# A change to a kernel

A Trainium2 kernel in raw Bass. Each change is traced through the code before it is run; then its result is given, and at the end why.

## The inputs

From the reference program:

~~~python
kernel_name = 'mk_dlrm_tower_d1_rec_r8_147a77'
~~~

The reference program's inputs, by name, type and shape:

~~~text
dense_ctx: float32 [512, 16]
ids: int32 [512, 16]
tbl_0: float32 [1250, 256]
tbl_1: float32 [1250, 256]
tbl_2: float32 [12500, 256]
tbl_3: float32 [1000, 256]
tbl_4: float32 [12500, 256]
tbl_5: float32 [1250, 256]
tbl_6: float32 [12500, 256]
tbl_7: float32 [1000, 256]
tbl_8: float32 [1250, 256]
tbl_9: float32 [1250, 256]
tbl_10: float32 [1250, 256]
tbl_11: float32 [12500, 256]
tbl_12: float32 [12500, 256]
tbl_13: float32 [1250, 256]
tbl_14: float32 [12500, 256]
tbl_15: float32 [12500, 256]
W_top1: float32 [64, 512]
b_top1: float32 [512]
W_top2: float32 [512, 256]
b_top2: float32 [256]
W_top3: float32 [256, 1]
L0_rec_Ws: float32 [3, 16, 256]
L0_rec_bs: float32 [3, 16]
~~~

## The kernel

This version passes the check below. Parts that the changes do not touch are left out, as marked.

~~~python
from contextlib import ExitStack
import numpy as np
import concourse.bass as bass
from concourse import mybir
F32 = mybir.dt.float32
I32 = mybir.dt.int32
ACT = mybir.ActivationFunctionType
AX = mybir.AxisListType
ALU = mybir.AluOpType
B, F, E = 512, 16, 256
P = 128
GB = P // F
NT = 4
UB = NT * GB
NU = B // UB
NV = 2
# ... lines 17 to 19 left out
NQ = 2
HB = UB // NQ
HC = P
CB = 2
SB = NQ * CB
NJ = 4
TR = P // NJ
PAIRS = F * (F - 1) // 2
COLS = PAIRS + F
YC = CB * COLS
NS = NU + 1
H1, H2 = 512, 256
HC1, HC2 = H1 // P, H2 // P
ROWS = 96
KROWS = ROWS + F + 1
VOCAB = [1250, 1250, 12500, 1000, 12500, 1250, 12500, 1000, 1250, 1250, 1250, 12500, 12500, 1250,
# ... lines 36 to 42 stand in the diff
DVE_SUMS = [(NU - 2, 0), (NU - 1, 1), (NU, 1)]
ACT_SUMS = STAGES[:STAGES.index((NU - 4, 0))] + [
# ... lines 45 to 61 stand in the diff
            return ctx.enter_context(nc.sbuf_tensor(name, shape, dt))
        def pb(name, shape):
            return ctx.enter_context(nc.psum_tensor(name, shape, F32))
        def sem(name):
            return ctx.enter_context(nc.semaphore(name))
        ids_sb = sb("ids_sb", [P, B // GB], I32)
        vocab_sb = sb("vocab_sb", [P, 3])
        idf = sb("idf", [P, B // GB])
        idw = sb("idw", [P, B // GB])
        idx = sb("idx", [P, B // GB], I32)
        X = sb("X", [P, NV, NT, E])
        XT = sb("XT", [P, NV, NQ, NC, HC])
        PR = sb("PR", [P, 2, NQ, NC, GB, COLS])
# ... lines 75 to 87 stand in the diff
        b0row_sb = sb("b0row_sb", [1, TR])
        minus_half = sb("minus_half", [1, CB * F])
        bias_sb = sb("bias_sb", [P, 3])
        floor_sb = sb("floor_sb", [P, 3])
        lifted_sb = sb("lifted_sb", [P, 3])
        bias2 = sb("bias2", [P, 1])
        w1_sb = sb("w1_sb", [KROWS, H1])
        w2_sb = sb("w2_sb", [P, HC1, H2])
# ... lines 96 to 103 stand in the diff
        YD = pb("YD", [P, 512])
        ZB = pb("ZB", [P, 512])
        zb = ZB[:, 0:2 * SB * F].rearrange("q (b g) -> q b g", g=F)
        mask_g_ps = ZB[:, P:P + F]
        ids_in = sem("ids_in")
        vocab_in = sem("vocab_in")
# ... lines 110 to 113 left out
        weights_in = sem("weights_in")
        dense_in = sem("dense_in")
# ... lines 116 to 119 left out
        minus_half_ready = sem("minus_half_ready")
        gathered = [[sem(f"gathered{v}{q}") for q in range(NQ)] for v in range(NV)]
# ... lines 122 to 126 left out
        u_ready = sem("u_ready")
        u_read = sem("u_read")
        y_ready = sem("y_ready")
        z0_ready = sem("z0_ready")
        mask_ready = sem("mask_ready")
        zx_ready = sem("zx_ready")
        zb_ready = sem("zb_ready")
        prod_ready = sem("prod_ready")
        act_summed = sem("act_summed")
        dve_summed = sem("dve_summed")
        pool_step = sem("pool_step")
# ... lines 138 to 144 stand in the diff
        output = sem("output")
# ... lines 146 to 153 stand in the diff
            if not isinstance(value, int) or value > 0:
                eng.wait_ge(s, value)
        def halves_filled(n):
            return NQ * (n + 1)
        def dve_done(n, h=NQ - 1):
            if isinstance(n, int) and n <= 0:
# ... lines 160 to 166 stand in the diff
            return STAGES.index(half) + 1 + (STAGES.index(half) > STAGES.index((NU - 1, 0))) + part
        def piece(s, part=None):
            return NU - 1 + PIECES.index((s, part)) if isinstance(s, int) and s >= NU - 2 else s + 1
        def piece_blocks(s, part=None):
            return PIECE_BLOCKS[PIECES.index((s, part))] if s >= NU - 2 else stage_blocks(s)
        def wait_sums(eng, half):
            if half in ACT_SUMS:
                eng.wait_ge(act_summed, ACT_SUMS.index(half) + 1)
            if half in DVE_SUMS:
                eng.wait_ge(dve_summed, DVE_SUMS.index(half) + 1)
            if half in FOLDS:
                eng.wait_ge(fold_summed, FOLDS.index(half) + 1)
# ... lines 179 to 192 stand in the diff
            if isinstance(s, int) and s >= NU - 2 and part != 1:
                return T_bank[0][0][:, 0:P].rearrange("q (b g) -> q b g", g=F)
# ... lines 195 to 225 stand in the diff
            sp.dma_start(ids_sb[:], ids).then_inc(ids_in, 16)
            sp.dma_start(ident_sb[:], ident).then_inc(ident_in, 16)
            sp.dma_start(bias_sb[:], bias).then_inc(bias_in, 16)
            for tile, src in ((w1l_sb, w1l), (w2l_sb, w2l), (w0_sb, w0), (mask_g_sb, mask_g),
                              (b0row_sb, b0row)):
                sp.dma_start(tile[:], src).then_inc(consts_in, 16)
# ... lines 232 to 249 stand in the diff
            pr = pr[:, :, first:first + F // 2 * h].rearrange("q n (k f g) -> q n k f g", f=h, g=h)
            if (f0, f1) == (0, h):
                pr = pr.rearrange("q n k f g -> q n k (f g)")
            else:
                pr = pr[:, :, 0, f0:f1, :]
# ... lines 255 to 257 left out
            return eng.tensor_tensor(pr, x0.broadcast_to(shape), x1.broadcast_to(shape), ALU.mult)
        def views(n, qs):
            if len(qs) == NQ:
                return (PR[:, n % 2, :, :, :, :].rearrange("q h c b s -> q (h c b) s"),
                        T[:, n % 2, :, :, :].rearrange("q h c n -> q (h c n)"),
                        XT[:, n % NV, :, :, :].rearrange("q h c n -> q (h c n)"))
            h = qs[0]
            return (PR[:, n % 2, h, :, :, :].rearrange("q c b s -> q (c b) s"),
                    T[:, n % 2, h, :, :].rearrange("q c n -> q (c n)"),
                    XT[:, n % NV, h, :, :].rearrange("q c n -> q (c n)"))
        @block.gpsimd
        def _(pool):
            def gather(n):
                wait(pool, transposed, halves_filled(n - NV))
                for g in range(NT):
                    pool.indirect_dma_start(
                        out=X[:, n % NV, g, :], out_offset=None, in_=table,
                        in_offset=bass.IndirectOffsetOnAxis(
                            ap=idx[:, NT * n + g:NT * n + g + 1], axis=0),
                    ).then_inc(gathered[n % NV][g // 2], 16)
# ... lines 278 to 286 stand in the diff
                    pr, _, x = views(n, qs)
                    multiply(nc.gpsimd, pr, x, x, (8, 0, pool_rows(n))).then_inc(pool_products, 1)
                if n < NU - 2:
                    gather(n + 2)
            pool.wait_ge(bias_in, 16)
            step = 0
            for s, l in FOLDS:
                b0 = act_share((s, l))
                q = prod[:, s % NPR, SB * l + b0:SB * (l + 1), :, :].rearrange("q b f g -> q b (f g)")
                if (s, l) == FOLDS[0]:
                    pool.wait_ge(prod_ready, outer_done((s, l)))
                    pool.tensor_scalar(q, q, bias_sb[:, l + 1:l + 2], 0.0, ALU.add, ALU.max)\
                        .then_inc(pool_step, 1)
                    step += 1
                    pool.wait_ge(pool_step, step)
                else:
                    pool.wait_ge(relu_ready, FOLDS.index((s, l)))
                pool.tensor_tensor(q[:, :, 0:P], q[:, :, 0:P], q[:, :, P:2 * P], ALU.add)\
                    .then_inc(pool_step, 1)
                step += 1
                pool.wait_ge(pool_step, step)
                pool.tensor_tensor(q[:, :, 0:P // 2], q[:, :, 0:P // 2], q[:, :, P // 2:P], ALU.add)\
                    .then_inc(folded, 1)
        @block.scalar
        def _(act):
            def fill(n, qs=(0, 1)):
                act.wait_ge(transposed, NQ * n + qs[-1] + 1)
                wait(act, dve_products, dve_done(n - NV))
                wait(act, pool_products, pool_done(n - NV))
                wait(act, u_ready, n - NV + 1)
                _, t, x = views(n, qs)
                act.activation(x, t, ACT.Copy).then_inc(xt_ready, len(qs))
            def square(n):
                wait(act, y_ready, 2 * (n - 1))
                act.wait_ge(xt_ready, halves_filled(n))
                pr, _, x = views(n, (0, 1))
                act.activation(pr[:, :, PAIRS:COLS], x.rearrange("q (n f) -> q n f", f=F), ACT.Square,
                               scale=ROOT_HALF).then_inc(squared, 1)
            def read_u(n, ls=(0, 1)):
                at = n * P
                if n == NU - 1:
                    l = ls[0]
                    act.wait_ge(u_ready, NU + l)
                    at += 3 * SB * F * l
                    act.activation(U[:, at:at + SB * F], u_psum(n, l), ACT.Copy).then_inc(u_read, 1)
                    return
                act.wait_ge(u_ready, n + 1 + (n == NU - 2))
                act.activation(U[:, at:at + 3 * P].rearrange("q (k w) -> q k w", k=2)[:, :, 0:SB * F],
                               YD[:, 0:P].rearrange("q (k w) -> q k w", k=2), ACT.Copy)\
                    .then_inc(u_read, 1)
            def sum_y(n, h):
                act.wait_ge(y_ready, 2 * n + h + 1)
                for b in range(CB):
                    y = Y[:, h, b * COLS:(b + 1) * COLS]
                    k = CB * h + b
                    last = act.activation(y, y, ACT.Relu, bias=bias2[:], scale=2.0,
                                          accum_out=zz[:, n, k:k + 1])
                last.then_inc(z0_ready, 1)
            def sum_prod(half, part=None):
# ... lines 346 to 348 left out
                for b in part or mine:
                    if half == (NU - 1, 0) and b == CB:
                        act.wait_ge(prod_ready, outer_done(half, 1))
                    q = prod[:, s % NPR, SB * l + b, :, :]
                    last = act.activation(q, q, ACT.Relu, bias=bias_sb[:, l + 1:l + 2],
                                          accum_out=sum_to(half)[:, b:b + 1])
                if b == mine[-1]:
                    last.then_inc(act_summed, 1)
            def relu_prod(half):
                s, l = half
# ... lines 359 to 394 stand in the diff
            act.wait_ge(bias_in, 16)
# ... lines 396 to 423 stand in the diff
            sum_y(NU - 2, 1)
            sum_prod((NU - 3, 0), [1, 2, 3])
            sum_prod((NU - 4, 1), [2])
            sum_y(NU - 1, 0)
            sum_prod((NU - 2, 0))
            sum_prod((NU - 4, 1), [3])
            sum_y(NU - 1, 1)
# ... lines 431 to 451 stand in the diff
            def link(ins):
                chain[0] += 1
                ins.then_inc(dve_step, 1)
                dve.wait_ge(dve_step, chain[0])
            dve.wait_ge(ids_in, 16)
            dve.wait_ge(vocab_in, 16)
            for cols in (slice(0, NT), slice(NT, B // GB)):
                link(dve.tensor_scalar(idw[:, cols], ids_sb[:, cols], 0.0, vocab_sb[:, 0:1], ALU.is_lt,
                                       ALU.mult))
                link(dve.scalar_tensor_tensor(out=idf[:, cols], in0=idw[:, cols],
                                              scalar=vocab_sb[:, 1:2], in1=ids_sb[:, cols],
                                              op0=ALU.add, op1=ALU.add))
# ... lines 464 to 469 stand in the diff
                .then_inc(bias2_ready, 1)
            dve.tensor_scalar(floor_sb[:], bias_sb[:], -1.0, None, ALU.mult).then_inc(floors_ready, 1)
            dve.tensor_scalar(lifted_sb[:], bias_sb[:], float(F * F), None, ALU.mult)\
                .then_inc(floors_ready, 1)
            dve.wait_ge(floors_ready, 2)
            def spread_z(s, part=None):
                b0, b1 = piece_blocks(s, part)
                if s < NU and b0 < SB:
                    dve.wait_ge(z0_ready, 2 * s + (1 if b1 == CB else 2))
                if s >= 1 and b1 > SB:
                    wait_sums(dve, (s - 1, 0))
                wait(dve, zb_ready, s if part is None and s < NU else
                     max(piece(*p) for p, (c0, c1) in zip([(NU - 3, None)] + PIECES, [(0, 2 * SB)] + PIECE_BLOCKS)
                         if c0 < b1 and b0 < c1 and piece(*p) < piece(s, part)))
                nb = b1 - b0
                dve.tensor_tensor(
                    zx[:, b0:b1, :],
                    zz[:, s, b0:b1].rearrange("q (b x) -> q b x", x=1).broadcast_to([P, nb, F]),
                    (mask_g_sb[:] if (s, part) == (NU - 1, 0) else mask_g_ps).rearrange("q (x g) -> q x g", x=1).broadcast_to([P, nb, F]),
                    ALU.mult).then_inc(zx_ready, 1)
            def outer(s, ls, part=None):
# ... lines 491 to 493 left out
                dve.wait_ge(zb_ready, piece(s, part))
                dve.wait_ge(u_read, min(s + 1, NU + (s == NU)))
                b0, b1 = SB * ls[0], SB * (ls[-1] + 1)
                if s == NU - 1 and ls == [0]:
                    b0, b1 = CB * part, CB * (part + 1)
                nb = b1 - b0
                dve.tensor_tensor(
                    prod[:, s % NPR, b0:b1, :, :],
                    stage_u(s)[:, b0:b1, :].rearrange("q b (f x) -> q b f x", x=1)
                    .broadcast_to([P, nb, F, F]),
                    zb_of(s, part)[:, b0:b1, :].rearrange("q b (x g) -> q b x g", x=1)
                    .broadcast_to([P, nb, F, F]), ALU.mult).then_inc(prod_ready, len(ls))
            def sum_prod(half):
                s, l = half
                dve.wait_ge(prod_ready, outer_done(half))
                for b in range(act_share(half), SB):
                    q = prod[:, s % NPR, SB * l + b, :, :].rearrange("q f g -> q (f g)")
                    last = dve.tensor_scalar(q, q, floor_sb[:, l + 1:l + 2], lifted_sb[:, l + 1:l + 2],
                                             ALU.max, ALU.add, accum_out=sum_to(half)[:, b:b + 1])
                last.then_inc(dve_summed, 1)
            def sum_fold(half):
# ... lines 515 to 517 left out
                q = prod[:, s % NPR, SB * l + b0:SB * (l + 1), :, :].rearrange("q b f g -> q b (f g)")
                dve.tensor_reduce(sum_to(half)[:, b0:SB], q[:, :, 0:P // 2], axis=AX.X, op=ALU.add)\
# ... lines 520 to 523 left out
            for n in range(NU):
                wait(dve, y_ready, 2 * (n - 1))
                left = [(8, pool_rows(n), 8)] if pool_rows(n) < 8 else []
                if n == 0:
                    for q in range(NQ):
                        dve.wait_ge(xt_ready, q + 1)
                        for rect in [(4, 0, 4)] + left + [(2, 0, 2), (1, 0, 1)]:
                            last = products(n, [q], rect)
                        last.then_inc(dve_products, 1)
                elif n < NU - 1:
# ... lines 534 to 565 left out
            outer(NU - 1, [0], 1)
            outer(NU - 1, [1], 1)
            sum_fold((NU - 3, 1))
            spread_z(NU)
            sum_prod((NU - 1, 1))
# ... lines 571 to 584 stand in the diff
                wait(pe, xt_ready, halves_filled(n - 2))
                wait(pe, dve_products, dve_done(n - 2))
                for h in hs:
                    pe.wait_ge(gathered[v][h], 32 * r + 32)
                    for c in range(NC):
                        last = pe.transpose(
                            T[:, v, h, c, :],
                            X[:, v, 2 * h:2 * h + 2, :].rearrange("q g (e c) -> q c (g e)", c=NC)
                            [:, c, :], ident_sb[:])
                    last.then_inc(transposed, 1)
            def layer_u(n, v, ls=(0, 1)):
                pe.wait_ge(xt_ready, halves_filled(n))
                if len(ls) == 2:
                    wait(pe, u_read, n)
                for l in ls:
                    for c in range(NC):
                        for j in range(NJ):
                            last = pe.matmul(
                                u_psum(n, l)[TR * j:TR * j + TR, :], (w1l_sb, w2l_sb)[l][:, c, :],
                                XT[:, v, :, c, CB * F * j:CB * F * (j + 1)],
                                start=c == 0, stop=c == NC - 1)
                last.then_inc(u_ready, 1)
            def contract(n, v, h, spreads=()):
                pe.wait_ge(dve_products, dve_done(n, h))
                wait(pe, pool_products, pool_done(n, h))
                pe.wait_ge(squared, n + 1)
                wait(pe, z0_ready, 2 * (n - 1) + h + 1)
                for c in range(NC):
                    if c >= NC - len(spreads):
                        spread_rows(*spreads[c - NC])
                    for j in range(NJ):
                        pe.matmul(
                            Y[TR * j:TR * j + TR, h, 0:YC], w0_sb[:, c, :],
                            PR[:, v, h, c, CB * j:CB * (j + 1), :].rearrange("q b s -> q (b s)"),
                            start=c == 0, stop=False)
                for j in range(NJ):
                    out_d = Y[TR * j:TR * j + TR, h, 0:YC].rearrange("q (b s) -> q b s", b=CB)
                    last = pe.matmul(out_d[:, :, PAIRS:COLS], b0row_sb[:],
                                     minus_half[:].rearrange("q (b f) -> q b f", b=CB),
                                     start=False, stop=True)
                last.then_inc(y_ready, 1)
            def spread_rows(s, part=None):
                b0, b1 = piece_blocks(s, part) if isinstance(s, int) else (0, 2 * SB)
                pe.wait_ge(zx_ready, piece(s, part))
                if not isinstance(s, int):
                    pe.wait_ge(prod_ready, 2 * s - 1)
                elif s == NU:
                    pe.wait_ge(prod_ready, outer_done((NU - 1, 0), 0))
                elif s == NU - 1:
                    pe.wait_ge(prod_ready, outer_done((s - 1, part)))
                elif s >= 1 and part != 0:
# ... lines 636 to 706 stand in the diff
            pe.wait_ge(minus_half_ready, 1)
            pe.matmul(mask_g_ps, ident_sb[:], mask_g_sb[:], start=True, stop=True).then_inc(mask_ready, 1)
            transpose(1, 1, 0, (0,))
            keep_busy(ZB[:, 2 * P:3 * P], 4)
            contract(0, 0, 0)
            transpose(1, 1, 0, (1,))
            layer_u(0, 0)
            contract(0, 0, 1)
            transpose(2, 0, 1)
# ... lines 716 to 734 stand in the diff
            spread_rows(NU - 3)
            contract(NU - 2, 1 - last, 1)
            contract(NU - 1, last, 0, [(NU - 2, 0)])
# ... lines 738 to 785 stand in the diff
    p = np.arange(P)
    first = np.concatenate([[0], np.cumsum(VOCAB)[:-1]])
    vocab = np.stack([np.tile(v, GB) for v in (np.array(VOCAB), first, first + np.array(VOCAB) - 1)],
                     axis=1).astype(f32)
    def stationary(l):
        w = np.zeros((2, EH, NC, 2, F), f32)
        for h in range(2):
# ... lines 793 to 799 stand in the diff
    for l in range(3):
# ... lines 801 to 809 stand in the diff
        "sel": sel,
        "w0": stationary(0), "w1l": stationary(1), "w2l": stationary(2),
        "b0row": np.tile(bs[0], 2)[None, :],
        "bias": np.stack([np.tile(b, P // F) for b in bs], axis=1),
        "w1": w1,
# ... lines 815 to 820 stand in the diff
    import concourse.bacc as bacc
    from concourse.bass_utils import run_bass_kernel_spmd
    nc = bacc.Bacc("TRN2", target_bir_lowering=False, num_devices=1)
    arrays, args = {}, {}
    for name, v in layout(inputs).items():
        v = np.ascontiguousarray(v)
# ... lines 827 to 829 left out
    out = nc.dram_tensor("out_0", (1, B), F32, kind="ExternalOutput").ap()
    build(nc, out=out, **args)
    r = run_bass_kernel_spmd(nc, [arrays], core_ids=[0])
    return r.results[0]["out_0"].reshape(B, 1)
~~~

## The check

Each version is built for the chip and then run in the instruction-level simulator with its race detector on. The run must end, and the outputs must be finite and agree with the reference within bounds. A version can fail by a data race, a semaphore race, a deadlock, NaN or inf, wrong values, a read of memory that it has not written, or a refusal by the build. The simulator fills memory that was never written with NaN and refuses most reads of bytes that still belong to an earlier tile.

## Change 1, to the kernel above

~~~diff
--- before.py
+++ after.py
@@ -36,7 +36,8 @@
          12500, 12500]
 FIRST_PAIR = {8: 0, 4: 64, 2: 96, 1: 112}
 ROOT_HALF = float(np.sqrt(np.float32(0.5)))
-POOL_ROWS = {0: 0, NU - 1: 8}
+POOL_FIRST = 2
+POOL_ROWS = {9: 5, 14: 5, NU - 1: 8}
 STAGES = [(s, l) for s in range(NU + 1) for l in range(2) if 0 <= s - l < NU]
 ACT_SHARE = {(NU - 2, 0): 2, (NU - 1, 1): 2, (NU, 1): 2, (NU - 3, 1): 0, (NU - 2, 1): 0}
 FOLDS = [(NU - 3, 1), (NU - 2, 1)]
@@ -45,17 +46,20 @@
     (NU - 4, 0), (NU - 3, 0), (NU - 2, 0), (NU - 4, 1), (NU - 1, 0), (NU - 1, 1), (NU, 1)]
 PIECES = [(NU - 2, 0), (NU - 2, 1), (NU - 1, 0), (NU - 1, 1), (NU, None)]
 PIECE_BLOCKS = [(0, SB), (SB, 2 * SB), (0, CB), (CB, 2 * SB), (SB, 2 * SB)]
-CHUNKS = [(0, 2), (2, 4), (4, 6), (6, 8), (8, 10), (10, 12), (12, 16)]
-LAST = len(CHUNKS) - 1
-FIRST = 5
-PW = 2 * UB
-LOOP = range(FIRST + 2, NU - 1)
+PC = 4
+NK = NU // PC
+PW = PC * UB
+LAST = NK - 1
+FLOW = 2
+FIRST = 7
+LOOP = range(3, FIRST)
+TOWER_LOOP = range(FIRST, NU - 1)
 def pool_rows(n):
-    return POOL_ROWS.get(n, 4)
+    return POOL_ROWS.get(n, 4) if n >= POOL_FIRST else 0
 def act_share(half):
     return ACT_SHARE.get(half, SB)
 def build(nc, table, ids, vocab, ident, mask_g, spread, sel, w0, w1l, w2l, b0row, bias,
-          w1, w2, b2, w3, dense, out):
+          w1, w2, b2, w3, b2row, w3row, dense, out):
     ctx = ExitStack()
     with ctx:
         def sb(name, shape, dt=F32):
@@ -75,13 +79,12 @@
         U = sb("U", [P, (NS + 2) * 2 * SB * F])
         zz = sb("zz", [P, NS + 1, 2 * SB])
         z2 = sb("z2", [P, NU, SB])
-        pair = sb("pair", [P, 3, 2, SB])
         zx = sb("zx", [P, 2 * SB, F])
         prod = sb("prod", [P, NPR, 2 * SB, F, F])
         ident_sb = sb("ident_sb", [P, P])
         mask_g_sb = sb("mask_g_sb", [P, F])
         spread_sb = sb("spread_sb", [P, P])
-        sel_sb = sb("sel_sb", [P, 2 * NJ, TR])
+        sel_sb = sb("sel_sb", [P, P // F, TR])
         w0_sb = sb("w0_sb", [P, NC, TR])
         w1l_sb = sb("w1l_sb", [P, NC, TR])
         w2l_sb = sb("w2l_sb", [P, NC, TR])
@@ -96,8 +99,13 @@
         b2_sb = sb("b2_sb", [P, HC2])
         w3_sb = sb("w3_sb", [P, HC2])
         H = sb("H", [KROWS, B])
-        h1 = sb("h1", [P, 3, HC1, P])
-        h2 = sb("h2", [P, 3, HC2, P])
+        h1 = sb("h1", [P, 2, HC1, PW])
+        h2 = sb("h2", [P, HC2, PW])
+        b2row_sb = sb("b2row_sb", [1, H2])
+        ones = sb("ones", [1, PW])
+        w3row_sb = sb("w3row_sb", [P, H2])
+        weighted = sb("weighted", [P, H2])
+        y_last = sb("y_last", [PW, 1])
         y_sb = sb("y_sb", [1, B])
         T = pb("T", [P, 2, NQ, NC, HC])
         Y = pb("Y", [P, 2, 512])
@@ -138,7 +146,9 @@
         relu_ready = sem("relu_ready")
         folded = sem("folded")
         fold_summed = sem("fold_summed")
-        paired = sem("paired")
+        zeroed = sem("zeroed")
+        h_in = sem("h_in")
+        h_last_in = sem("h_last_in")
         selected = sem("selected")
         hidden1 = sem("hidden1")
         hidden2 = sem("hidden2")
@@ -146,8 +156,8 @@
         h_ready = sem("h_ready")
         h1_ready = sem("h1_ready")
         h1_dve = sem("h1_dve")
+        last_done = sem("last_done")
         h2_ready = sem("h2_ready")
-        h2_dve = sem("h2_dve")
         y_done = sem("y_done")
         stored = sem("stored")
         def wait(eng, s, value):
@@ -160,7 +170,7 @@
                 return 1 + h if n == 0 else 0
             return NU + 1 + h if isinstance(n, int) and n == NU - 1 else n + 2
         def pool_done(n, h=NQ - 1):
-            return NU - 1 + h if isinstance(n, int) and n == NU - 1 else n
+            return n + 1 - POOL_FIRST + (h if isinstance(n, int) and n == NU - 1 else 0)
         def stage_blocks(s):
             return (SB if s == NU else 0), (SB if s == 0 else 2 * SB)
         def outer_done(half, part=0):
@@ -179,14 +189,11 @@
         def sum_to(half):
             s, l = half
             return zz[:, s + 1, SB:2 * SB] if l == 0 else z2[:, s - 1, :]
-        def sums_of(n0, n1):
+        def sums_of(k):
+            n0, n1 = PC * k, PC * (k + 1)
             return zz[:, n0:n1, 0:SB], zz[:, n0 + 1:n1 + 1, SB:2 * SB], z2[:, n0:n1, :]
         def stage_u(s):
             return U[:, s * P:(s + 1) * P].rearrange("q (b f) -> q b f", f=F)
-        def samples(k):
-            return slice(CHUNKS[k][0] * UB, CHUNKS[k][1] * UB)
-        def width(k):
-            return (CHUNKS[k][1] - CHUNKS[k][0]) * UB
         T_bank = [[T[:, p, q, :, :].rearrange("q c n -> q (c n)") for q in range(NQ)]
                   for p in range(2)]
         def zb_of(s, part=None):
@@ -195,31 +202,22 @@
             return zb
         def u_psum(n, l):
             if isinstance(n, int) and n == NU - 1:
-                return T_bank[0][1][:, 0:SB * F] if l else YD[:, 4 * P - SB * F:4 * P]
+                return T_bank[0][1][:, 0:SB * F] if l else YD[:, 2 * P:2 * P + SB * F]
             return YD[:, SB * F * l:SB * F * (l + 1)]
-        def in_flow(k):
-            return k < LAST - 1
-        def selected_psum(k):
-            return YD[0:ROWS, P:P + width(k)]
-        def hidden1_psum(k):
-            w = width(k)
-            banks = [YD[:, P:]] if in_flow(k) else [T_bank[1][0]] if k < LAST else [Y[:, 0, :], Y[:, 1, :]]
-            return [b[:, 0:HC1 // len(banks) * w].rearrange("q (c n) -> q c n", n=w) for b in banks]
+        def hidden1_psum(k, half):
+            bank = (YD[:, P:], YD[:, P:]) if k < FLOW else (YD[:, P:], T_bank[1][1]) if k < LAST else \
+                (Y[:, 1, :], YD[:, P:])
+            return bank[half][:, 0:2 * PW].rearrange("q (c n) -> q c n", n=PW)
         def hidden2_psum(k, c):
-            w = width(k)
-            if in_flow(k):
-                return YD[:, P + w * (c + 1):P + w * (c + 2)]
-            return T_bank[1][c][:, 0:w] if k == LAST else T_bank[0][1][:, w * (c + 1):w * (c + 2)]
+            return YD[:, P + PW * c:P + PW * (c + 1)] if k < FLOW else T_bank[1][0][:, PW * c:PW * (c + 1)]
         def output_psum(k):
-            w = width(k)
-            if k < LAST - 2:
-                return YD[0:1, 3 * P:3 * P + w]
-            at = 2 * P + PW * (k - LAST + 2)
-            return T_bank[0][1][0:1, at:at + w]
+            return YD[0:1, 3 * P:4 * P] if k < FLOW else T_bank[0][1][0:1, 2 * P:3 * P]
+        selected_psum = Y[2 * TR:3 * TR, 0, 0:PW]
+        last_psum = T_bank[1][1][:, 2 * PW:2 * PW + H2]
         def h1_of(k, c):
-            return h1[:, 0 if in_flow(k) else k - LAST + 2, c, 0:width(k)]
-        def h2_of(k, c):
-            return h2[:, 0 if in_flow(k) else k - LAST + 2, c, 0:width(k)]
+            return h1[:, 1 if k == LAST else 0, c, :]
+        def columns(k):
+            return slice(PW * k, PW * (k + 1)) if isinstance(k, int) else bass.ds(PW * k, PW)
         block = ctx.enter_context(nc.Block())
         @block.sync
         def _(sp):
@@ -232,18 +230,31 @@
             sp.wait_ge(xt_ready, 1)
             sp.dma_start(spread_sb[:], spread).then_inc(spread_in, 16)
             sp.wait_ge(xt_ready, 2 * NQ)
-            for tile, src in ((sel_sb, sel), (w1_sb, w1), (w2_sb, w2), (b2_sb, b2), (w3_sb, w3)):
+            for tile, src in ((sel_sb, sel), (w1_sb, w1), (w2_sb, w2), (b2_sb, b2), (w3_sb, w3),
+                              (b2row_sb, b2row), (w3row_sb, w3row)):
                 sp.dma_start(tile[:], src).then_inc(weights_in, 16)
             sp.dma_start(H[ROWS:KROWS, :], dense).then_inc(dense_in, 16)
-            for k in range(LAST - 1):
-                sp.wait_ge(z0_ready, 2 * CHUNKS[k][1])
-                wait_sums(sp, (CHUNKS[k][1], 1))
-                wait(sp, selected, k)
-                for l, src in enumerate(sums_of(*CHUNKS[k])):
-                    sp.dma_start(pair[:, l, :, :], src).then_inc(paired, 16)
-            sp.wait_ge(y_done, len(CHUNKS))
-            sp.dma_start(out, y_sb[:]).then_inc(stored, 16)
-            sp.wait_ge(stored, 16)
+            sp.wait_ge(zeroed, 1)
+            def to_rows(k, l):
+                src = sums_of(k)[l]
+                for g in range(P // F):
+                    sp.dma_start(H[TR * l:TR * l + F, PW * k + SB * PC * g:PW * k + SB * PC * (g + 1)]
+                                 .rearrange("q (n b) -> q n b", b=SB), src[F * g:F * (g + 1), :, :])\
+                        .then_inc(h_in if k < LAST else h_last_in, 16)
+            for k in range(LAST):
+                wait_sums(sp, (PC * (k + 1), 1))
+                sp.wait_ge(z0_ready, 2 * PC * (k + 1))
+                for l in range(3):
+                    to_rows(k, l)
+            sp.wait_ge(z0_ready, 2 * NU)
+            to_rows(LAST, 0)
+            wait_sums(sp, (NU - 1, 0))
+            to_rows(LAST, 1)
+            sp.wait_ge(y_done, LAST)
+            sp.dma_start(out[:, 0:PW * LAST], y_sb[:, 0:PW * LAST]).then_inc(stored, 16)
+            sp.wait_ge(last_done, 1)
+            sp.dma_start(out[:, PW * LAST:B].rearrange("x (n y) -> (x n) y", y=1), y_last[:]).then_inc(stored, 16)
+            sp.wait_ge(stored, 32)
         def multiply(eng, pr, x0, x1, rect):
             h, f0, f1 = rect
             first = FIRST_PAIR[h]
@@ -278,9 +289,9 @@
             pool.wait_ge(index_ready, 1)
             gather(0)
             pool.wait_ge(index_ready, 2)
-            gather(1)
-            gather(2)
-            for n in range(1, NU):
+            for n in range(1, POOL_FIRST + 2):
+                gather(n)
+            for n in range(POOL_FIRST, NU):
                 wait(pool, y_ready, 2 * (n - 1))
                 for qs in ([[0], [1]] if n == NU - 1 else [[0, 1]]):
                     pool.wait_ge(xt_ready, NQ * n + qs[-1] + 1)
@@ -359,36 +370,26 @@
                 act.wait_ge(prod_ready, outer_done(half))
                 q = prod[:, s % NPR, SB * l + act_share(half):SB * (l + 1), :, :]
                 act.activation(q, q, ACT.Relu, bias=bias_sb[:, l + 1:l + 2]).then_inc(relu_ready, 1)
-            def read_selected(k):
-                act.wait_ge(selected, k + 1)
-                act.activation(H[0:ROWS, samples(k)], selected_psum(k), ACT.Copy).then_inc(h_ready, 1)
-            def read_hidden1(k, c=None):
-                act.wait_ge(hidden1, HC1 * k + HC1 // len(hidden1_psum(k)))
-                p, to = hidden1_psum(k)[0], h1[:, 0 if in_flow(k) else k - LAST + 2, :, 0:width(k)]
-                if c is not None:
-                    p, to = p[:, c, :], to[:, c, :]
-                act.activation(to, p, ACT.Relu).then_inc(h1_ready, 1)
+            def read_hidden1(k, half):
+                act.wait_ge(hidden1, 2 * k + half + 1)
+                act.activation(h1[:, 1 if k == LAST else 0, 2 * half:2 * half + 2, :], hidden1_psum(k, half),
+                               ACT.Relu).then_inc(h1_ready, 1)
             def read_hidden2(k, c):
-                act.wait_ge(hidden2, HC2 * k + (c + 1 if k == LAST else HC2))
-                act.activation(h2_of(k, c), hidden2_psum(k, c), ACT.Relu, bias=b2_sb[:, c:c + 1])\
+                act.wait_ge(hidden2, 2 * k + c + 1)
+                act.activation(h2[:, c, :], hidden2_psum(k, c), ACT.Relu, bias=b2_sb[:, c:c + 1])\
                     .then_inc(h2_ready, 1)
             def read_output(k):
                 act.wait_ge(output, k + 1)
-                act.activation(y_sb[:, samples(k)], output_psum(k), ACT.Copy).then_inc(y_done, 1)
-            def read_tower(n):
-                k = (n - FIRST) // 2
-                if (n - FIRST) % 2 == 0:
-                    if 0 <= k - 1:
-                        for c in range(HC2):
-                            read_hidden2(k - 1, c)
-                    if 0 <= k and in_flow(k):
-                        read_selected(k)
-                else:
-                    if 0 <= k - 1:
-                        act.wait_ge(hidden1, HC1 * (k + 1))
-                        read_output(k - 1)
-                    if 0 <= k and in_flow(k):
-                        read_hidden1(k)
+                act.activation(y_sb[:, columns(k)], output_psum(k), ACT.Copy).then_inc(y_done, 1)
+            def read_between(n):
+                k, part = (n - FIRST) // PC, (n - FIRST) % PC
+                if 0 <= k < FLOW and part >= 1:
+                    (read_hidden1(k, 1) if part == 1 else read_hidden2(k, part - 2))
+            def read_behind(n):
+                k, part = (n - FIRST) // PC, (n - FIRST) % PC
+                if 0 <= k < FLOW and part in (0, 3):
+                    act.wait_ge(u_ready, n + 1 + (n == NU - 2))
+                    (read_hidden1(k, 0) if part == 0 else read_output(k))
             act.dma_start(vocab_sb[:], vocab).then_inc(vocab_in, 16)
             fill(0, (0,))
             fill(0, (1,))
@@ -396,28 +397,31 @@
             act.wait_ge(bias2_ready, 1)
             for n in range(NU - 1):
                 if n >= 1:
+                    read_behind(n - 1)
                     read_u(n - 1)
-                if n == FIRST + 2:
-                    act.wait_ge(weights_in, 16 * 5)
-                read_tower(n - 1)
+                if n == FIRST:
+                    act.wait_ge(weights_in, 16 * 7)
                 if n >= 1:
                     sum_y(n - 1, 0)
+                if n >= 2:
+                    fill(n + 1)
+                read_between(n)
                 square(n)
                 if n == 0:
                     fill(1, (0,))
                     fill(1, (1,))
                 if n >= 1:
                     sum_y(n - 1, 1)
-                if 1 <= n < NU - 1:
-                    fill(n + 1)
+                if n == 1:
+                    fill(2)
                 for half in STAGES:
                     if half[0] == n - 2 and half != (NU - 4, 1):
                         sum_prod(half)
             sum_prod((NU - 4, 1), [0])
             square(NU - 1)
+            read_behind(NU - 2)
             read_u(NU - 2)
             read_u(NU - 1, (0,))
-            read_tower(NU - 2)
             sum_y(NU - 2, 0)
             sum_prod((NU - 4, 1), [1])
             sum_prod((NU - 3, 0), [0])
@@ -431,21 +435,18 @@
             read_u(NU - 1, (1,))
             relu_prod((NU - 2, 1))
             sum_prod((NU - 1, 0))
-            read_hidden2(LAST - 2, 0)
-            read_hidden2(LAST - 2, 1)
+            read_hidden1(LAST - 1, 0)
+            read_hidden1(LAST - 1, 1)
             sum_prod((NU - 1, 1))
-            read_selected(LAST - 1)
             sum_prod((NU, 1))
-            read_hidden1(LAST - 1)
-            read_output(LAST - 2)
-            read_selected(LAST)
-            read_hidden1(LAST, 0)
-            read_hidden1(LAST, 1)
+            act.wait_ge(selected, 1)
+            act.activation(H[2 * TR:3 * TR, columns(LAST)], selected_psum, ACT.Copy).then_inc(h_ready, 1)
             read_hidden2(LAST - 1, 0)
+            for c in range(2):
+                act.wait_ge(hidden1, 2 * LAST + 1)
+                act.activation(h1_of(LAST, c), hidden1_psum(LAST, 0)[:, c, :], ACT.Relu).then_inc(h1_ready, 1)
             read_hidden2(LAST - 1, 1)
-            read_hidden2(LAST, 0)
             read_output(LAST - 1)
-            read_output(LAST)
         @block.vector
         def _(dve):
             chain = [0]
@@ -464,6 +465,8 @@
                 dve.tensor_scalar(idx[:, cols], idf[:, cols], vocab_sb[:, 1:2], vocab_sb[:, 2:3],
                                   ALU.max, ALU.min).then_inc(index_ready, 1)
             dve.memset(minus_half[:], -0.5).then_inc(minus_half_ready, 1)
+            dve.memset(ones[:], 1.0).then_inc(minus_half_ready, 1)
+            dve.memset(H[0:ROWS, :], 0.0).then_inc(zeroed, 1)
             link(dve.memset(zz[:, 0, SB:2 * SB], 0.0))
             dve.wait_ge(bias_in, 16)
             dve.tensor_scalar(bias2[:], bias_sb[:, 0:1], 2.0, None, ALU.mult)\
@@ -571,14 +574,14 @@
             outer(NU, [1])
             sum_fold((NU - 2, 1))
             sum_prod((NU, 1))
-            dve.wait_ge(weights_in, 16 * 5)
-            dve.wait_ge(hidden1, HC1 * (LAST + 1))
-            for c in range(HC1 // 2):
-                dve.tensor_scalar(h1_of(LAST, HC1 // 2 + c), hidden1_psum(LAST)[1][:, c, :], 0.0, None, ALU.max)\
+            dve.wait_ge(weights_in, 16 * 7)
+            dve.wait_ge(hidden1, 2 * LAST + 2)
+            for c in range(2):
+                dve.tensor_scalar(h1_of(LAST, 2 + c), hidden1_psum(LAST, 1)[:, c, :], 0.0, None, ALU.max)\
                     .then_inc(h1_dve, 1)
-            dve.wait_ge(hidden2, HC2 * (LAST + 1))
-            dve.tensor_scalar(h2_of(LAST, 1), hidden2_psum(LAST, 1), b2_sb[:, 1:2], 0.0, ALU.add, ALU.max)\
-                .then_inc(h2_dve, 1)
+            dve.wait_ge(hidden2, 2 * LAST + 1)
+            dve.scalar_tensor_tensor(out=weighted[:], in0=last_psum, scalar=0.0, in1=w3row_sb[:], op0=ALU.max,
+                                     op1=ALU.mult, accum_out=y_last[:]).then_inc(last_done, 1)
         @block.tensor
         def _(pe):
             def transpose(n, v, r, hs=(0, 1)):
@@ -636,71 +639,66 @@
                     pe.wait_ge(prod_ready, outer_done((s - 1, min(s - 1, 1))))
                 pe.matmul(zb_of(s, part)[:, b0:b1, :], spread_sb[:], zx[:, b0:b1, :], start=True, stop=True)\
                     .then_inc(zb_ready, 1)
-            def select(to, l, src):
-                to = to[TR * l:TR * (l + 1), :].rearrange("q (m s b) -> q m s b", s=UB // (NQ * CB), b=CB)
-                for j in range(NJ):
-                    for h in range(2):
-                        last = pe.matmul(to[:, :, 4 * h + j, :], sel_sb[:, 2 * j + h, :],
-                                         src.rearrange("q n (d b) -> q n d b", b=CB),
-                                         start=True, stop=True)
-                return last
-            def select_chunk(to, layers):
-                for l, src in enumerate(layers):
-                    last = select(to, l, src)
+            def select(to, src):
+                to = to.rearrange("q (g n b) -> q g n b", n=PC, b=SB)
+                for g in range(P // F):
+                    last = pe.matmul(to[:, g, :, :], sel_sb[:, g, :], src, start=True, stop=True)
                 last.then_inc(selected, 1)
-            def first_hidden(k, cols):
-                w = 0 if not isinstance(k, int) else k
-                per = HC1 // len(hidden1_psum(w))
-                for c in range(HC1):
-                    pe.matmul(hidden1_psum(w)[c // per][:, c % per, :], w1_sb[:, c * P:(c + 1) * P],
-                              H[:, cols], start=True, stop=True).then_inc(hidden1, 1)
+            def first_hidden(k, half):
+                w = k if isinstance(k, int) else 0
+                for c in range(2):
+                    at = (2 * half + c) * P
+                    last = pe.matmul(hidden1_psum(w, half)[:, c, :], w1_sb[:, at:at + P], H[:, columns(k)],
+                                     start=True, stop=True)
+                last.then_inc(hidden1, 1)
             def second_hidden(k, c):
-                w = 0 if not isinstance(k, int) else k
+                w = k if isinstance(k, int) else 0
                 for q in range(HC1):
                     last = pe.matmul(hidden2_psum(w, c), w2_sb[:, q, c * P:(c + 1) * P], h1_of(w, q),
                                      start=q == 0, stop=q == HC1 - 1)
                 last.then_inc(hidden2, 1)
             def outputs(k):
-                w = 0 if not isinstance(k, int) else k
+                w = k if isinstance(k, int) else 0
                 for q in range(HC2):
-                    last = pe.matmul(output_psum(w), w3_sb[:, q:q + 1], h2_of(w, q), start=q == 0,
+                    last = pe.matmul(output_psum(w), w3_sb[:, q:q + 1], h2[:, q, :], start=q == 0,
                                      stop=q == HC2 - 1)
                 last.then_inc(output, 1)
-            def tower_select(n, k):
-                pe.wait_ge(u_read, n)
-                first = k if isinstance(k, int) else 1
-                if first == 0:
-                    pe.wait_ge(weights_in, 16 * 5)
-                    pe.wait_ge(dense_in, 16)
-                if first >= 1:
-                    pe.wait_ge(h1_ready, k)
-                if not isinstance(k, int) or in_flow(k):
-                    pe.wait_ge(paired, 16 * 3 * (k + 1))
-                    select_chunk(selected_psum(0), [pair[:, l, :, :] for l in range(3)])
-                if first >= 1:
-                    for c in range(HC2):
-                        second_hidden(k - 1, c)
-            def tower_hidden(n, k):
-                pe.wait_ge(u_read, n)
-                pe.wait_ge(h_ready, k + 1)
-                wait(pe, h2_ready, HC2 * k)
-                if not isinstance(k, int) or k >= 1:
-                    outputs(k - 1)
-                first_hidden(k, slice(PW * k, PW * (k + 1)) if isinstance(k, int)
-                             else bass.ds(PW * k, PW))
             def keep_busy(to, count):
                 for _ in range(count):
                     pe.matmul(to, ident_sb[:], ident_sb[:], start=True, stop=True)
             pe.wait_ge(ident_in, 16)
             keep_busy(ZB[:, 2 * P:3 * P], 10)
-            def step(n, v, r):
-                first = n if isinstance(n, int) else LOOP[0]
+            def step(n, v, r, k=None, part=None):
                 contract(n - 1, 1 - v, 0)
-                if first == 2:
+                if isinstance(n, int) and n == 2:
                     pe.wait_ge(spread_in, 16)
                 spread_rows(n - 2)
+                transpose(n + 1, 1 - v, r + v)
+                if part is not None and part >= 1:
+                    pe.wait_ge(u_read, n)
+                if part == 1:
+                    pe.wait_ge(h1_ready, 2 * k + 1)
+                    first_hidden(k, 1)
+                elif part in (2, 3):
+                    pe.wait_ge(h1_ready, 2 * k + 2)
+                    if part == 3:
+                        pe.wait_ge(h2_ready, 2 * k + 1)
+                    second_hidden(k, part - 2)
                 contract(n - 1, 1 - v, 1)
-                transpose(n + 1, 1 - v, r + v)
+                if part == 0:
+                    pe.wait_ge(weights_in, 16 * 7)
+                    pe.wait_ge(dense_in, 16)
+                    pe.wait_ge(h_in, 16 * 24 * (k + 1))
+                    pe.wait_ge(u_read, n)
+                    first_hidden(k, 0)
+                elif part == 1:
+                    pe.wait_ge(h1_ready, 2 * k + 2)
+                elif part == 2:
+                    pe.wait_ge(h2_ready, 2 * k + 1)
+                elif part == 3:
+                    pe.wait_ge(h2_ready, 2 * k + 2)
+                    outputs(k)
+                layer_u(n, v)
             transpose(0, 0, 0)
             keep_busy(ZB[:, 2 * P:3 * P], 8)
             pe.wait_ge(consts_in, 16 * 5)
@@ -716,19 +714,13 @@
             layer_u(1, 1)
             for n in range(2, LOOP[0]):
                 step(n, n % NV, n // NV)
-                if n == FIRST:
-                    tower_select(n, 0)
-                if n == FIRST + 1:
-                    tower_hidden(n, 0)
-                layer_u(n, n % NV)
             with nc.tensor.Fori(1, len(LOOP) // NV + 1) as i:
-                n = NV * i + FIRST
-                step(n, 1, i + FIRST // NV)
-                tower_select(n, i)
-                layer_u(n, 1)
-                step(n + 1, 0, i + FIRST // NV + 1)
-                tower_hidden(n + 1, i)
-                layer_u(n + 1, 0)
+                step(NV * i + 1, 1, i)
+                step(NV * i + 2, 0, i + 1)
+            with nc.tensor.Fori(0, len(TOWER_LOOP) // PC) as i:
+                for part in range(PC):
+                    n = FIRST + part
+                    step(PC * i + n, n % NV, PC // NV * i + n // NV, i, part)
             last = (NU - 1) % NV
             layer_u(NU - 1, last, (0,))
             contract(NU - 2, 1 - last, 0)
@@ -738,48 +730,34 @@
             contract(NU - 1, last, 1, [(NU - 2, 1), (NU - 1, 0)])
             layer_u(NU - 1, last, (1,))
             spread_rows(NU - 1, 1)
-            pe.wait_ge(h1_ready, LAST - 1)
-            for c in range(HC2):
-                second_hidden(LAST - 2, c)
+            pe.wait_ge(h_in, 16 * 24 * LAST)
+            pe.wait_ge(y_done, LAST - 1)
+            pe.wait_ge(u_read, NU)
+            for half in range(2):
+                first_hidden(LAST - 1, half)
             spread_rows(NU)
-            pe.wait_ge(u_read, NU + 1)
-            pe.wait_ge(h2_ready, HC2 * (LAST - 1))
-            wait_sums(pe, (NU - 4, 1))
-            select_chunk(selected_psum(LAST - 1), sums_of(*CHUNKS[LAST - 1]))
-            outputs(LAST - 2)
-            pe.wait_ge(h_ready, LAST)
-            first_hidden(LAST - 1, samples(LAST - 1))
-            n0, n1 = CHUNKS[LAST]
-            to = selected_psum(LAST)
-            select(to, 0, zz[:, n0:n1, 0:SB])
-            wait_sums(pe, (NU - 1, 0))
-            select(to, 1, zz[:, n0 + 1:n1 + 1, SB:2 * SB])
+            pe.wait_ge(h1_ready, 2 * LAST)
+            second_hidden(LAST - 1, 0)
+            second_hidden(LAST - 1, 1)
+            pe.wait_ge(minus_half_ready, 2)
+            pe.matmul(last_psum, ones[:], b2row_sb[:], start=True, stop=False)
             for half in STAGES:
-                if half[1] == 1 and half[0] > n0:
+                if half[1] == 1 and half[0] > PC * LAST:
                     wait_sums(pe, half)
-            select(to, 2, z2[:, n0:n1, :]).then_inc(selected, 1)
-            pe.wait_ge(h1_ready, LAST)
-            pe.wait_ge(y_done, LAST - 1)
-            second_hidden(LAST - 1, 0)
-            pe.wait_ge(h_ready, LAST + 1)
-            first_hidden(LAST, samples(LAST))
-            second_hidden(LAST - 1, 1)
+            select(selected_psum, sums_of(LAST)[2])
+            pe.wait_ge(h_last_in, 16 * 16)
+            pe.wait_ge(h_ready, 1)
+            for half in range(2):
+                first_hidden(LAST, half)
             for q in range(HC1):
-                if q < HC1 // 2:
-                    pe.wait_ge(h1_ready, LAST + 1 + q)
+                if q < 2:
+                    pe.wait_ge(h1_ready, 2 * LAST + 1 + q)
                 else:
-                    pe.wait_ge(h1_dve, 1 + q - HC1 // 2)
-                for c in range(HC2):
-                    tile = pe.matmul(hidden2_psum(LAST, c), w2_sb[:, q, c * P:(c + 1) * P], h1_of(LAST, q),
-                                     start=q == 0, stop=q == HC1 - 1)
-                    if q == HC1 - 1:
-                        tile.then_inc(hidden2, 1)
-            pe.wait_ge(h2_ready, HC2 * LAST)
+                    pe.wait_ge(h1_dve, q - 1)
+                tile = pe.matmul(last_psum, h1_of(LAST, q), w2_sb[:, q, :], start=False, stop=q == HC1 - 1)
+            tile.then_inc(hidden2, 1)
+            pe.wait_ge(h2_ready, 2 * LAST)
             outputs(LAST - 1)
-            pe.wait_ge(h2_ready, HC2 * LAST + 1)
-            pe.wait_ge(h2_dve, 1)
-            pe.wait_ge(y_done, LAST)
-            outputs(LAST)
 def layout(inputs):
     f32 = np.float32
     a = {k: np.asarray(v) for k, v in inputs.items()}
@@ -793,7 +771,7 @@
             w[h, :, :, h, :] = a["L0_rec_Ws"][l].T.reshape(EH, NC, F)
         return w.reshape(P, NC, TR)
     group = p // F
-    sel = np.zeros((P, 2 * NJ, TR), f32)
+    sel = np.zeros((P, P // F, TR), f32)
     sel[p, group, p % F] = 1
     bs = a["L0_rec_bs"]
     w1 = np.zeros((KROWS, H1), f32)
@@ -801,9 +779,11 @@
         w1[TR * l:TR * l + F] = a["W_top1"][F * l:F * l + F]
     w1[ROWS:ROWS + F] = a["W_top1"][3 * F:]
     w1[ROWS + F] = a["b_top1"]
+    slot = np.arange(B).reshape(NK, P // F, PC, NQ, CB)
+    slot = slot.reshape(NK, NJ, 2, PC, NQ, CB).transpose(0, 3, 4, 2, 1, 5).reshape(B)
     return {
         "table": np.concatenate([a[f"tbl_{f}"] for f in range(F)], axis=0),
-        "ids": a["ids"].reshape(B // GB, P).T, "vocab": vocab,
+        "ids": a["ids"][slot].reshape(B // GB, P).T, "vocab": vocab,
         "ident": np.eye(P, dtype=f32),
         "mask_g": (p[:, None] % F == np.arange(F)).astype(f32),
         "spread": (group[:, None] == group[None, :]).astype(f32),
@@ -815,6 +795,7 @@
         "w2": a["W_top2"].reshape(H1 // P, P, H2).transpose(1, 0, 2),
         "b2": a["b_top2"].reshape(H2 // P, P).T,
         "w3": a["W_top3"].reshape(H2 // P, P).T,
+        "b2row": a["b_top2"][None, :], "w3row": np.tile(a["W_top3"].T, (P, 1)),
         "dense": np.concatenate([a["dense_ctx"].T, np.ones((1, B), f32)]),
     }
 def kernel(**inputs):
~~~

### Trace

1. Hunks in order.
 - Constants: `POOL_FIRST=2`; `POOL_ROWS` 9:5, 14:5, 15:8; PC=4, PW=128, LAST=3, FLOW=2, `LOOP`=3..6, `TOWER_LOOP`=7..14.
 - SBUF: `pair` dropped; `sel_sb`, `h1`, `h2` resized; `b2row_sb`, `ones`, `w3row_sb`, `weighted`, `y_last` new.
 - Semaphores: `zeroed`, `h_in`, `h_last_in`, `last_done` replace `paired`, `h2_dve`. `pool_done` is shifted.
 - PSUM: helpers over YD, Y and T_bank remapped.
 - Sync: sums go by DMA straight into H rows.
 - Pool: gathers 1 to 3 come first, products from n=2.
 - ACT: tower reads regrouped, `fill(n+1)` moved ahead of `square(n)`.
 - DVE: memsets of `ones` and H, a fused final reduction.
 - PE: `step` rewritten, two loops, new tail.
 - Layout: ids permuted by `slot`.

2. Pool counts. Products run for n=2..15, with two increments at 15. `pool_done(2)`=1, `pool_done(14)`=13, `pool_done(15,h)`=14+h: all match. For n=0 and 1 the value is at most 0 and `wait` skips it; `pool_rows` is 0 there, so `left` gives DVE all eight rows (lines 534-565 are left out). `gather(3)` waits `transposed` 4, reached after `transpose(1,…,(1,))`, which of Pool's work needs only gathers 0 and 1. No cycle.

3. PE loop indices. `Fori(1,3)` gives n=3,4 and 5,6. `step(3,1,1)` transposes 4 with r=2, and `step(4,0,2)` transposes 5 with r=2: both are n//2. The tower loop at i=0, part 0 is n=7, r=3 and transposes 8 with r=4; the last trip is n=14, r=7, transposing 15 with r=7. Symbolic `spread_rows` now starts at s=1: `2*s-1` is 1, equal to `outer_done((0,0))`; at s=2 it is 3, the position of (1,1). Blocks (0,8) equal `stage_blocks(1)`.

4. Could the earlier `fill(n+1)` deadlock? It needs `transposed` 2n+4, produced in `step(n)` after `contract(n-1,0)` and `spread_rows(n-2)`. Those need `squared` n (ACT trip n-1), z0 of n-2, and sums (n-3,0), also trip n-1. All precede. The fill still waits `u_ready` n and both product counts for n-1, and its `transposed` 2n+4 covers `square(n-1)`, so the old XT half is free.

5. Is the H data ordered? DVE clears H[0:96]; sync waits `zeroed`. Dense rows 96:113 are disjoint. Chunk k needs sums through (4k+4,1) and z0 8(k+1). `h_in` takes 24 DMAs of 16 per chunk. Could chunk 1 increments satisfy the wait for 384? Chunk 1 needs sums (8,1), hence `spread_rows(8)` in `step(10)`, behind PE's 384 wait in `step(7)`. Likewise chunk 2 needs (12,1), produced after the 768 wait in `step(11)`. The last chunk uses `h_last_in` and its wait is the full total, 256. The Trainium skill says only the full count proves that DMA data landed; each wait takes a full count.

6. Does sync cover DVE's share of (14,0) when moving `zz[:,13:17]`? `wait_sums(sp,(15,0))` names only ACT. However `spread_z(15,…)` calls `wait_sums(dve,(14,0))`, including `dve_summed` 1, before the product that ACT sums as (15,0). That chain covers it.

7. YD in flow, k=0. Step 7 writes hidden1 half 0 after `u_read` 7, then U(7). ACT trip 8 waits `u_ready` 8 before reading half 0 and then U. Step 8 waits `u_read` 8 and `h1_ready` 1, and writes half 1; ACT reads it in `read_between(8)` while PE runs `contract(7,1)` in Y. PE waits `h1_ready` 2 before `layer_u(8)`. Steps 9 and 10 repeat this with `h2_ready` 1 and 2. `outputs(0)` at 384:512 is read after `u_ready` 11, and step 11 waits `u_read` 11 before its next YD write. The PSUM rule that two engines must not share a bank and quadrant at once is met by these waits. ACT's earlier items in trip 8, `sum_y(7,0)` and `fill(9)`, need only PE work issued before half 1, so no cycle.

8. End of flow. `read_behind(14)` waits `u_ready` 16, so `layer_u(15,(0,))` into YD[256:320] has finished; hidden2(1,1) was read there under `h2_ready` 4. PE waits `y_done` 2 and `u_read` 16 before hidden1(2,0) overwrites YD.

9. Tail order. PE waits `h_in` 1152 before `spread_rows(16)`. Does chunk 2 depend on that spread? It ends at (12,1), summed by ACT before sum (15,0). ACT then sums (15,0) using spreads (15,0) and (15,1), already issued, and reads hidden1(2). PE issues the spread for 16 before waiting `h1_ready` 6. ACT can therefore reach (16,1).

10. T_bank[1][1] carries hidden1(2,1) in 0:256 and `last_psum` in 256:512. `h1_ready` 6 shows ACT finished before `ones` opens the group with start=True; nothing else starts in that bank during accumulation, so its bits survive. T_bank[1][0] holds both hidden2(2) halves: could ACT read c=0 while PE writes c=1? The wait is only 5, but ACT has just passed `selected` 1, issued after the c=1 matmuls; matmuls complete in program order.

11. Last chunk. `selected_psum` Y[64:96,0] is free once ACT sum (16,1) is waited, as that follows `sum_y(15,·)`. `h_ready` then covers H[64:96]. Hidden1 counts are 7 (Y bank 1, ACT) and 8 (YD, DVE), in different banks. `h1_ready` 7, 8 and `h1_dve` 1, 2 gate the four accumulations. `hidden2` reaches 7, DVE's wait. `h2_ready` 6, `output` 3, `y_done` 3, `last_done` 1 and `stored` 32 all match.

12. Sample order. The sum for unit n sits on group 2j+gg at block 2h+cb, where position in the unit is (h,gg,j,cb). `slot` transposes (k,j,gg,n,h,cb) to (k,n,h,gg,j,cb), so H column 128k+16g+4n+b is the original sample. Dense columns and outputs therefore stay natural. `select` uses the same (g n b).

13. Final operands. Ones [1,128] against b2row [1,256] gives bias on 128 samples; h1 as stationary against w2 gives [128,256]. The DVE op has one PSUM input and one SBUF input, which is legal. Its `accum_out` must add the products although op1 is mult; the Trainium skill does not say which operation accumulates in this form. `w3row` is covered by `weights_in` 112, seven DMAs. SBUF shrinks: h1 and h2 lose 4096 bytes, against 3588 of new per-partition buffers, and `pair` goes too.

14. Weighing: no race, cycle or unwritten read was found. The riskiest access is PE and ACT sharing T_bank[1][0], closed by `act.wait_ge(selected, 1)`. The open doubt is the accumulator form, which would give wrong values. The forecast is a pass.

Verdict before the run: it passes the check (chance of passing: 82 in 100).

### Result

The version passed the check. It also gave the right result on a Trainium2 chip.

## Why change 1 passed

A near version failed with a data race:

~~~text
PsumBankConflict: PSUM bank conflict (core 0): PE WRITE(YD) and the earlier Activation READ(YD) both use PSUM bank 6, partitions 0-31, and nothing orders them: the earlier instruction is Activation instruction #101 and engine PE is only synchronized with Activation instructions through #100.
Prior Instruction I-622 : ACT Activation wait:S[u_ready]>=8 out=[dt.float32@U_set+896:[[2432, 128], [192, 2], [1, 64]]] in=[dt.float32@YD_set:[[512, 128], [1, 128]], 0, 1, 0] func=ActivationFunctionType.Copy  update:S[u_read]++1
[cut]
~~~

From that version to this one (the hunks that bear on the fault; 7 others are left out):

~~~diff
--- before.py
+++ after.py
@@ -674,4 +675,6 @@
                 spread_rows(n - 2)
                 transpose(n + 1, 1 - v, r + v)
+                if part is not None and part >= 1:
+                    pe.wait_ge(u_read, n)
                 if part == 1:
                     pe.wait_ge(h1_ready, 2 * k + 1)
~~~

The change keeps the tower's hidden activations for chunks 0 and 1 in YD, the bank that ACT also reads to fill U, and regroups the writes. The break that fits the message is in `step(8)`, part 1.

ACT's trip 8 runs `read_hidden1(0, 0)`, which raises `h1_ready` to 1, and then `read_u(7)`. PE's wait on `h1_ready` 1 therefore proves only the first read. This version adds `if part is not None and part >= 1:` with `pe.wait_ge(u_read, n)`. With n=8, all eight U reads, 0 to 7, have finished before `first_hidden(k, 1)` writes YD.

The near version lacked those two lines. Its message names the ACT read I-622: `U_set+896` is 7*128, and the wait is `u_ready` 8, so it is `read_u(7)`. ACT #101 is unordered while PE is synchronized through #100, which fits `read_hidden1(0, 0)` and `h1_ready` 1. The PE instruction is not named; it is likely the first matmul of `first_hidden(0, 1)`. `layer_u` has its own `u_read` wait.

The deciding rule is the message's and the PSUM page's: two engines on one bank and quadrant need an order, even at different columns. The read is of YD columns 0:128 and the write starts at column 128. The page says that on the chip such an overlap raises `PSUM_COLLISION`; no run of the near version on the chip is shown.

The trace in hindsight. The forecast was right. Step 7 decided it: "Step 8 waits `u_read` 8 and `h1_ready` 1" names the wait missing from the near version, though step 14 ranked T_bank[1][0] as the riskiest place instead. Step 1 is wrong on one item: `sel_sb` is not resized, since `2 * NJ` and `P // F` are both 8; nothing later rests on it. Recounted: 24*16=384, 1152 for three chunks, 256 for the last, 4096 bytes lost against 3588 added, `hidden2` 7.

Step 2 touched left-out lines for DVE's eight rows; step 6 relies on `spread_z` calls that are not printed. The run settles step 13's doubt for these inputs: `accum_out` with `op1=ALU.mult` gave the right sums in the simulator and on the chip.

To carry over. When new matmul results share a PSUM bank with an older tile, list every read another engine makes of that bank in program order, and check that the writer's wait covers the last one that no wait places after the write, not merely the read that raises the awaited semaphore.
